# Layer-0 attention pipeline reworked from seven slots to six per sequence: row-max tiles packed into three steps, stages rescheduled

A Trainium2 kernel in raw Bass, reviewed for correctness before it was run.

## The reference

~~~python
import numpy as np
import jax
import jax.numpy as jnp
def _softmax(x, axis=-1):
    return jax.nn.softmax(x, axis=axis)
def _gelu(x):
    return jax.nn.gelu(x, approximate=True)
def _silu(x):
    return jax.nn.silu(x)
def _sigmoid(x):
    return jax.nn.sigmoid(x)
def _layernorm(x, axis=-1, eps=1e-05):
    m = jnp.mean(x, axis=axis, keepdims=True)
    v = jnp.var(x, axis=axis, keepdims=True)
    return (x - m) / jnp.sqrt(v + eps)
def _scatter_add(tgt, idx, src, axis=0):
    return tgt.at[idx].add(src)
def _segment_sum(src, seg, n):
    return jax.ops.segment_sum(src, seg, n)
kernel_name = 'mk_xattn_ffn_d2_seqx_r4_fed4ad'
def setup_inputs(seed: int=0):
    np.random.seed(seed)
    _w = jnp.asarray
    def _rec_inputs():
        import jax
        import jax.numpy as jnp
        _rk = jax.random.key(seed)
        x = 7.22e-05 + 1 * jax.random.normal(jax.random.fold_in(_rk, 1), (8, 112, 256), jnp.float32)
        _lenS = 112 - jax.random.randint(jax.random.fold_in(_rk, 7), (8,), 0, max(1, 112 // 4) + 1, jnp.int32)
        _lenS2 = 375 - jax.random.randint(jax.random.fold_in(_rk, 8), (8,), 0, max(1, 375 // 4) + 1, jnp.int32)
        _ctx_1024P = jax.random.normal(jax.random.fold_in(_rk, 11), (8, 16, 256), jnp.float32)
        _ctx_1024c = jax.random.dirichlet(jax.random.fold_in(_rk, 511), 0.3 * jnp.ones((16,), jnp.float32), (8, 375))
        _ctx_1024t = jnp.einsum('bsk,bkd->bsd', _ctx_1024c, _ctx_1024P)
        _ctx_1024t = _ctx_1024t * jax.lax.rsqrt(jnp.mean(jnp.square(_ctx_1024t)) + 1e-12) * 0.953939
        ctx_1024 = 4.13588e-05 + 0.999923 * (_ctx_1024t + 0.3 * jax.random.normal(jax.random.fold_in(_rk, 611), (8, 375, 256), jnp.float32))
        _validS = jnp.arange(112)[None, :] < _lenS[:, None]
        _validS2 = jnp.arange(375)[None, :] < _lenS2[:, None]
        _causal = jnp.tril(jnp.ones((112, 112), dtype=bool))
        mask_BxS2_ff1 = jnp.where(jnp.ones((8, 375), dtype=bool), 1.0, 0.0).astype(jnp.float32)
        return (x, ctx_1024, mask_BxS2_ff1)
    x, ctx_1024, mask_BxS2_ff1 = _rec_inputs()
    def _L0_xattn_setup():
        import jax, jax.numpy as jnp
        import numpy as np
        HEADS = 16
        D_MODEL = 256
        D_K = D_MODEL // HEADS
        key = jax.random.key(seed)
        ks = jax.random.split(key, 11)
        B, S, D = (4, 512, D_MODEL)
        q = jax.random.normal(ks[0], (B, S, D), dtype=jnp.float32)
        k = jax.random.normal(ks[1], (B, S, D), dtype=jnp.float32)
        v = jax.random.normal(ks[2], (B, S, D), dtype=jnp.float32)
        s = 1.0 / np.sqrt(D)
        Wq = jax.random.normal(ks[3], (D, D), dtype=jnp.float32) * s
        bq = jax.random.normal(ks[4], (D,), dtype=jnp.float32) * 0.01
        Wk = jax.random.normal(ks[5], (D, D), dtype=jnp.float32) * s
        bk = jax.random.normal(ks[6], (D,), dtype=jnp.float32) * 0.01
        Wv = jax.random.normal(ks[7], (D, D), dtype=jnp.float32) * s
        bv = jax.random.normal(ks[8], (D,), dtype=jnp.float32) * 0.01
        Wo = jax.random.normal(ks[9], (D, D), dtype=jnp.float32) * s
        bo = jax.random.normal(ks[10], (D,), dtype=jnp.float32) * 0.01
        return {'q': q, 'k': k, 'v': v, 'Wq': Wq, 'bq': bq, 'Wk': Wk, 'bk': bk, 'Wv': Wv, 'bv': bv, 'Wo': Wo, 'bo': bo}
    _L0_xattn_all = _L0_xattn_setup()
    _L0_xattn_in = {k: v for k, v in _L0_xattn_all.items() if k in ('Wq', 'bq', 'Wk', 'bk', 'Wv', 'bv', 'Wo', 'bo')}
    del _L0_xattn_all
    def _L0_ffn_setup():
        import jax, jax.numpy as jnp
        import numpy as np
        def _moe_forward(x, Wg, W1, b1, W2, b2):
            B, S, H = x.shape
            E = Wg.shape[1]
            tokens = x.reshape(-1, H)
            T = tokens.shape[0]
            C = -(-T // E)
            logits = tokens @ Wg
            gates = jax.nn.softmax(logits, axis=-1)
            idx = jnp.argmax(gates, axis=1)
            mask1 = jax.nn.one_hot(idx, E, dtype=gates.dtype)
            locations1 = jnp.cumsum(mask1, axis=0) - 1.0
            mask1 = mask1 * (locations1 < C).astype(gates.dtype)
            loc_s = jnp.sum(locations1 * mask1, axis=1).astype(jnp.int32)
            gates1 = jnp.sum(gates * mask1, axis=1)
            loc_oh = jax.nn.one_hot(loc_s, C, dtype=gates.dtype)
            dispatch = mask1[:, :, None] * loc_oh[:, None, :]
            combine = gates1[:, None, None] * dispatch
            expert_in = jnp.einsum('tec,th->ech', dispatch, tokens)
            hidden = jax.nn.relu(jnp.einsum('ech,ehf->ecf', expert_in, W1) + b1[:, None, :])
            expert_out = jnp.einsum('ecf,efh->ech', hidden, W2) + b2[:, None, :]
            out = jnp.einsum('tec,ech->th', combine, expert_out)
            return out.reshape(B, S, H)
        key = jax.random.key(seed)
        ks = jax.random.split(key, 6)
        B, S, H, F, E = (4, 512, 256, 1024, 8)
        x = jax.random.normal(ks[0], (B, S, H), dtype=jnp.float32)
        Wg = jax.random.normal(ks[1], (H, E), dtype=jnp.float32) * (1.0 / np.sqrt(H))
        W1 = jax.random.normal(ks[2], (E, H, F), dtype=jnp.float32) * (1.0 / np.sqrt(H))
        b1 = jnp.zeros((E, F), dtype=jnp.float32)
        W2 = jax.random.normal(ks[3], (E, F, H), dtype=jnp.float32) * (1.0 / np.sqrt(F))
        b2 = jnp.zeros((E, H), dtype=jnp.float32)
        return {'x': x, 'Wg': Wg, 'W1': W1, 'b1': b1, 'W2': W2, 'b2': b2}
    _L0_ffn_all = _L0_ffn_setup()
    _L0_ffn_in = {k: v for k, v in _L0_ffn_all.items() if k in ('Wg', 'W1', 'b1', 'W2', 'b2')}
    del _L0_ffn_all
    def _L1_xattn_setup():
        import jax, jax.numpy as jnp
        import numpy as np
        import math
        B, L, D, NUM_HEADS = (4, 512, 256, 16)
        HEAD_SIZE = D // NUM_HEADS
        key = jax.random.key(seed)
        ks = jax.random.split(key, 9)
        s = 1.0 / math.sqrt(D)
        return {'query_states': jax.random.normal(ks[0], (B, L, D), jnp.float32), 'key_states': jax.random.normal(ks[1], (B, L, D), jnp.float32), 'value_states': jax.random.normal(ks[2], (B, L, D), jnp.float32), 'attention_mask': jnp.ones((B, L), jnp.float32), 'Wq': jax.random.normal(ks[3], (D, D), jnp.float32) * s, 'bq': jnp.zeros((D,), jnp.float32), 'Wk': jax.random.normal(ks[4], (D, D), jnp.float32) * s, 'bk': jnp.zeros((D,), jnp.float32), 'Wv': jax.random.normal(ks[5], (D, D), jnp.float32) * s, 'bv': jnp.zeros((D,), jnp.float32)}
    _L1_xattn_all = _L1_xattn_setup()
    _L1_xattn_in = {k: v for k, v in _L1_xattn_all.items() if k in ('Wq', 'bq', 'Wk', 'bk', 'Wv', 'bv')}
    del _L1_xattn_all
    def _L1_ffn_setup():
        import jax, jax.numpy as jnp
        import numpy as np
        LORA_DIM = 16
        LORA_TOKEN_INDEX = 1
        B, S, D, H = (4, 512, 256, 1024)
        key = jax.random.key(seed)
        ks = jax.random.split(key, 6)
        x = jax.random.normal(ks[0], (B, S, D), dtype=jnp.float32)
        W1 = jax.random.normal(ks[1], (H, D), dtype=jnp.float32) * 0.02
        b1 = jnp.zeros((H,), dtype=jnp.float32)
        W2 = jax.random.normal(ks[2], (D, H), dtype=jnp.float32) * 0.02
        b2 = jnp.zeros((D,), dtype=jnp.float32)
        scale = jnp.asarray(0.001, dtype=jnp.float32)
        return {'x': x, 'W1': W1, 'b1': b1, 'W2': W2, 'b2': b2, 'scale': scale}
    _L1_ffn_all = _L1_ffn_setup()
    _L1_ffn_in = {k: v for k, v in _L1_ffn_all.items() if k in ('W1', 'b1', 'W2', 'b2', 'scale')}
    del _L1_ffn_all
    return {'x': x, 'ctx_1024': ctx_1024, 'mask_BxS2_ff1': mask_BxS2_ff1, 'L0_xattn_Wq': _L0_xattn_in['Wq'], 'L0_xattn_bq': _L0_xattn_in['bq'], 'L0_xattn_Wk': _L0_xattn_in['Wk'], 'L0_xattn_bk': _L0_xattn_in['bk'], 'L0_xattn_Wv': _L0_xattn_in['Wv'], 'L0_xattn_bv': _L0_xattn_in['bv'], 'L0_xattn_Wo': _L0_xattn_in['Wo'], 'L0_xattn_bo': _L0_xattn_in['bo'], 'L0_ffn_Wg': _L0_ffn_in['Wg'], 'L0_ffn_W1': _L0_ffn_in['W1'], 'L0_ffn_b1': _L0_ffn_in['b1'], 'L0_ffn_W2': _L0_ffn_in['W2'], 'L0_ffn_b2': _L0_ffn_in['b2'], 'L1_xattn_Wq': _L1_xattn_in['Wq'], 'L1_xattn_bq': _L1_xattn_in['bq'], 'L1_xattn_Wk': _L1_xattn_in['Wk'], 'L1_xattn_bk': _L1_xattn_in['bk'], 'L1_xattn_Wv': _L1_xattn_in['Wv'], 'L1_xattn_bv': _L1_xattn_in['bv'], 'L1_ffn_W1': _L1_ffn_in['W1'], 'L1_ffn_b1': _L1_ffn_in['b1'], 'L1_ffn_W2': _L1_ffn_in['W2'], 'L1_ffn_b2': _L1_ffn_in['b2'], 'L1_ffn_scale': _L1_ffn_in['scale']}
def reference(x, ctx_1024, mask_BxS2_ff1, L0_xattn_Wq, L0_xattn_bq, L0_xattn_Wk, L0_xattn_bk, L0_xattn_Wv, L0_xattn_bv, L0_xattn_Wo, L0_xattn_bo, L0_ffn_Wg, L0_ffn_W1, L0_ffn_b1, L0_ffn_W2, L0_ffn_b2, L1_xattn_Wq, L1_xattn_bq, L1_xattn_Wk, L1_xattn_bk, L1_xattn_Wv, L1_xattn_bv, L1_ffn_W1, L1_ffn_b1, L1_ffn_W2, L1_ffn_b2, L1_ffn_scale):
    import jax
    import jax.numpy as jnp
    def _L0_xattn_ref(q, k, v, Wq, bq, Wk, bk, Wv, bv, Wo, bo):
        import jax, jax.numpy as jnp
        import numpy as np
        HEADS = 16
        D_MODEL = 256
        D_K = D_MODEL // HEADS
        B, Sq, D = q.shape
        Sk = k.shape[1]
        q_ = (q @ Wq.T + bq).reshape(B, Sq, HEADS, D_K).transpose(0, 2, 1, 3)
        k_ = (k @ Wk.T + bk).reshape(B, Sk, HEADS, D_K).transpose(0, 2, 1, 3)
        v_ = (v @ Wv.T + bv).reshape(B, Sk, HEADS, D_K).transpose(0, 2, 1, 3)
        scores = jnp.einsum('bhqd,bhkd->bhqk', q_, k_) / jnp.sqrt(jnp.float32(D_K))
        attn = jax.nn.softmax(scores, axis=-1)
        ctx = jnp.einsum('bhqk,bhkd->bhqd', attn, v_)
        concat = ctx.transpose(0, 2, 1, 3).reshape(B, Sq, D)
        return concat @ Wo.T + bo
    def _L0_ffn_ref(x, Wg, W1, b1, W2, b2):
        import jax, jax.numpy as jnp
        import numpy as np
        def _moe_forward(x, Wg, W1, b1, W2, b2):
            B, S, H = x.shape
            E = Wg.shape[1]
            tokens = x.reshape(-1, H)
            T = tokens.shape[0]
            C = -(-T // E)
            logits = tokens @ Wg
            gates = jax.nn.softmax(logits, axis=-1)
            idx = jnp.argmax(gates, axis=1)
            mask1 = jax.nn.one_hot(idx, E, dtype=gates.dtype)
            locations1 = jnp.cumsum(mask1, axis=0) - 1.0
            mask1 = mask1 * (locations1 < C).astype(gates.dtype)
            loc_s = jnp.sum(locations1 * mask1, axis=1).astype(jnp.int32)
            gates1 = jnp.sum(gates * mask1, axis=1)
            loc_oh = jax.nn.one_hot(loc_s, C, dtype=gates.dtype)
            dispatch = mask1[:, :, None] * loc_oh[:, None, :]
            combine = gates1[:, None, None] * dispatch
            expert_in = jnp.einsum('tec,th->ech', dispatch, tokens)
            hidden = jax.nn.relu(jnp.einsum('ech,ehf->ecf', expert_in, W1) + b1[:, None, :])
            expert_out = jnp.einsum('ecf,efh->ech', hidden, W2) + b2[:, None, :]
            out = jnp.einsum('tec,ech->th', combine, expert_out)
            return out.reshape(B, S, H)
        return _moe_forward(x, Wg, W1, b1, W2, b2)
    def _L1_xattn_ref(query_states, key_states, value_states, attention_mask, Wq, bq, Wk, bk, Wv, bv):
        import jax, jax.numpy as jnp
        import numpy as np
        import math
        B, L, D, NUM_HEADS = (4, 512, 256, 16)
        HEAD_SIZE = D // NUM_HEADS
        q = jnp.einsum('bld,de->ble', query_states, Wq) + bq
        k = jnp.einsum('bld,de->ble', key_states, Wk) + bk
        v = jnp.einsum('bld,de->ble', value_states, Wv) + bv
        scores = jnp.einsum('bqd,bkd->bqk', q, k) / math.sqrt(HEAD_SIZE)
        scores = scores + (1.0 - attention_mask)[:, None, :] * -10000.0
        probs = jax.nn.softmax(scores, axis=-1)
        context = jnp.einsum('bqk,bkd->bqd', probs, v)
        return context
    def _L1_ffn_ref(x, W1, b1, W2, b2, scale):
        import jax, jax.numpy as jnp
        import numpy as np
        LORA_DIM = 16
        LORA_TOKEN_INDEX = 1
        B, S, D, H = (4, 512, 256, 1024)
        Bx, Sx, Dx = x.shape
        Hx = W1.shape[0]
        lt = jax.lax.dynamic_slice_in_dim(x, LORA_TOKEN_INDEX, LORA_DIM, axis=1)
        even = lt[:, ::2, :]
        odd = lt[:, 1::2, :]
        m1 = (even[:, :4, :, None] * odd[:, :4, None, :]).reshape(Bx, Hx, Dx)
        m2 = (even[:, 4:, :, None] * odd[:, 4:, None, :]).reshape(Bx, Dx, Hx)
        h = jnp.einsum('bsd,hd->bsh', x, W1) + scale * jnp.einsum('bsd,bhd->bsh', x, m1) + b1
        h = jax.nn.gelu(h, approximate=False)
        out = jnp.einsum('bsh,oh->bso', h, W2) + scale * jnp.einsum('bsh,boh->bso', h, m2) + b2
        return out
    x = x + _L0_xattn_ref(_layernorm(x, axis=-1), ctx_1024, ctx_1024, L0_xattn_Wq, L0_xattn_bq, L0_xattn_Wk, L0_xattn_bk, L0_xattn_Wv, L0_xattn_bv, L0_xattn_Wo, L0_xattn_bo)
    x = x + _L0_ffn_ref(_layernorm(x, axis=-1), L0_ffn_Wg, L0_ffn_W1, L0_ffn_b1, L0_ffn_W2, L0_ffn_b2)
    x = x + _L1_xattn_ref(_layernorm(x, axis=-1), ctx_1024, ctx_1024, mask_BxS2_ff1, L1_xattn_Wq, L1_xattn_bq, L1_xattn_Wk, L1_xattn_bk, L1_xattn_Wv, L1_xattn_bv)
    x = x + _L1_ffn_ref(_layernorm(x, axis=-1), L1_ffn_W1, L1_ffn_b1, L1_ffn_W2, L1_ffn_b2, L1_ffn_scale)
    return x
_drawn_inputs = setup_inputs
def setup_inputs(seed=0):
    import zlib
    import numpy as np
    out = dict(_drawn_inputs(seed))
    spreads = {'L0_ffn_b1': (0.0, 0.314),
     'L0_ffn_b2': (0.0, 0.1),
     'L1_xattn_bq': (0.0, 0.1),
     'L1_xattn_bk': (0.0, 0.8),
     'L1_xattn_bv': (0.0, 0.1),
     'L1_ffn_b1': (0.0, 0.36),
     'L1_ffn_b2': (0.0, 0.1)}
    factors = {'L0_xattn_bq': 4.812, 'L0_xattn_bk': 8.0}
    for name, (base, spread) in spreads.items():
        noise = np.random.default_rng([zlib.crc32(name.encode()), seed]).standard_normal(out[name].shape)
        drawn = base * np.exp(spread * noise) if base else spread * noise
        out[name] = jnp.asarray(drawn.astype(out[name].dtype))
    for name, factor in factors.items():
        out[name] = (out[name] * factor).astype(out[name].dtype)
    return out
~~~

## The kernel before

This version passed the check below.

Parts that the change does not touch are left out, as marked.

~~~python
from contextlib import ExitStack
import numpy as np
import concourse.bass as bass
from concourse import mybir
ALU = mybir.AluOpType
ACT = mybir.ActivationFunctionType
F32 = mybir.dt.float32
BF16 = mybir.dt.bfloat16
I32 = mybir.dt.int32
AX = mybir.AxisListType
P = 128
NB, S, D = 8, 112, 256
S2, KC = 375, 125
NKC = S2 // KC
DT = D // P
H, DK = 16, 16
E, F = 8, 1024
FT = F // P
CAP = NB * S // E
T = NB * S
EPS = 1e-5
PAIRS = 4
GROUPS = H // PAIRS
VW = DK + 1
RING = 4
SLOTS = 7
SCORE_STEPS = 3
SCORE_AT = {0: 0, 2: 1, 4: 2}
MAX_AT = {1: 0, 3: 1, 5: 2, 6: 3}
WEIGHTED_AT = {5: (0, 1, 2)}
WEIGHTED_LAST = {1: (0,), 3: (1,), 5: (2,)}
LOW, HIGH = 8, 9
HALVES = ((LOW, range(0, 2)), (HIGH, range(2, 4)))
PIPE = {
    0: [("NM1", 0), ("C1", 1), ("D5", 2), ("V0", -1)],
    1: [("C2", 1), ("C6", 2), ("K0", -2), ("D6", 2)],
    2: [("C3", 1)],
    3: [("V1", -1)],
    4: [("L2", 1), ("ND0", -1), ("K1", -2)],
    5: [],
    6: [("U", 0), ("NM0", -1), ("C4", 1), ("V2", -1), ("C5", 1), ("ND1", -1)],
}
FIRST_K = 1
QW, QCHUNKS, FIRST_Q = 2 * S, NB // 2, 1
Q_SLOTS = {(0, 2): "QX", (0, 3): "Q0", (1, 2): "Q1"}
GATHER_AHEAD = 2
AT_STEPS = NB + 5
FFN_AT = 9
NPAIR = NB // 2
FFN_STEPS = FFN_AT + 8
QS = 4
OQ = D // QS
def first_of(i):
    j = i - FFN_AT
    return {0: 0, 1: 1, 3: 2, 5: 3}.get(j)
def second_of(i):
    j = i - FFN_AT
    return {2: 0, 4: 1, 6: 2, 7: 3}.get(j)
CTX_FILL = {"C2": 1, "C3": 1, "C4": 2, "C6": 1}
CTX_AT = {(6, 1): 1, (6, 4): 1, (7, 0): 1, (7, 4): 2}
CTX_BEFORE_EXPERTS = 7
CTX_AFTER_FIRST_UP = 1
CTX_BEHIND_FOLD = 1
CTX_IN_SECOND = {0: 1, 1: 1}
CTX_BANKS = (2, 3, 6, 7)
ROW_PARTS = ((0, 1), (1, 2), (2, 4), (4, E))
PART_OF = [n for n, (lo, hi) in enumerate(ROW_PARTS) for _ in range(lo, hi)]
def steps():
    for i in range(-1, NB + 2):
        for u in range(SLOTS):
            yield i, u
def blocks_of(step):
    return [divmod(2 * step + x, NKC) for x in range(2)]
def extras(i, u):
    for stage, behind in PIPE[u]:
        first = FIRST_K if stage[0] == "K" else 0
        if first <= i - behind < NB:
            yield stage, i - behind
    if (i % 2, u) in Q_SLOTS and i >= 0 and i // 2 + 1 < QCHUNKS:
        yield Q_SLOTS[i % 2, u], i // 2 + 1
def weighted_in(i, u):
    return (WEIGHTED_LAST if i == NB - 1 else WEIGHTED_AT).get(u, ()) if 0 <= i < NB else ()
def combined_in(i):
    return {0: (1, 2), 4: (6, 7)}.get(i, (i + 2,) if i < 4 else ())
def norm_orders():
    moments = [(n, b) for n in (1, 2) for b in range(NB)] + [(3, 0)]
    rows = [(n, b) for n in (1, 2) for b in range(NB)]
    for i in range(AT_STEPS):
        moments += [(3, b) for b in combined_in(i)]
        rows += [(4, i - 5)] * (0 <= i - 5 < NB - 1)
        rows += [(3, i)] * (i < NB)
        moments += [(4, i - 4)] * (0 <= i - 4 < NB)
        rows += [(4, NB - 1)] * (i - 4 == NB - 1)
    return ({k: n + 1 for n, k in enumerate(moments)}, {k: n + 1 for n, k in enumerate(rows)})
MOMENTS, ROWS_DONE = norm_orders()
def build(nc, A):
    out = A["out"]
    with ExitStack() as ctx:
        def sb(name, shape, dt=F32):
            return ctx.enter_context(nc.sbuf_tensor(name, shape, dt))
        def sem(name):
            return ctx.enter_context(nc.semaphore(name))
        xg_dram = nc.dram_tensor("expert_in_dram", (2 * T, D), F32).ap()
        even_dram = nc.dram_tensor("even_rows_dram", (NB, 4, D), F32).ap()
        u_dram = nc.dram_tensor("x_by_odd_rows_dram", (NPAIR, 4, 2 * S), F32).ap()
        eo_dram = nc.dram_tensor("expert_out_dram", (T, D), F32).ap()
        ctxT = sb("ctxT", [P, DT, NB * S2])
        xres = sb("xres", [S, NB, D])
        xn = sb("xn", [S, NB, D])
        xT = sb("xT", [P, DT, T])
        w_in = sb("w_in", [P, 4, DT, D])
        ident = sb("ident", [P, P])
        identb = sb("identb", [P, P], BF16)
# ... lines 114 to 118 left out
        browL1 = sb("browL1", [S, 2, D])
        mv = sb("mv", [S, NB, 2])
        stats = sb("stats", [S, NB, 6])
        veps = sb("veps", [S, NB])
        rstd = sb("rstd", [S, NB])
        neghalf = sb("neghalf", [S, NB])
        ctxV = sb("ctxV", [P, NB * NKC, D])
        heads = sb("heads", [P, 3 * DT * S2 + DT * 2 * T + 2 * PAIRS * 4 * S])
        at = [0]
        def cut(region, n):
            a = at[0]
            at[0] += n
            assert at[0] <= region.shape[1], (at[0], region.shape)
            return region[:, a:a + n]
        kt = [cut(heads, DT * S2).rearrange("p (m k) -> p m k", m=DT) for _ in range(3)]
        qz = cut(heads, DT * 2 * T).rearrange("p (m a t) -> p m a t", m=DT, a=2)
        pT = [cut(heads, PAIRS * 4 * S).rearrange("p (j n) -> p j n", j=PAIRS) for _ in range(2)]
        def weights(b, step):
            return pT[step if b < NB - 1 else step % 2]
        at[0] = 0
        w_at1 = cut(heads, 2 * DT * D).rearrange("p (w k e) -> p w k e", w=2, k=DT)
        bq_wide = cut(heads, DT * S).rearrange("p (k s) -> p k s", k=DT)
        w1f = cut(heads, DT * F).rearrange("p (k f) -> p k f", k=DT)
        w2f = cut(heads, FT * D).rearrange("p (f o) -> p f o", f=FT)
        hid = [cut(heads, FT * S).rearrange("p (f s) -> p f s", f=FT) for _ in range(2)]
        evenq = cut(heads, NB * D).rearrange("p (b o) -> p b o", b=NB)
        odd2 = cut(heads, 2 * DT * 32).rearrange("p (n k j) -> p n k j", n=2, k=DT)
        wv_at1 = w_in[:, 0]
        vones = [sb(f"vones{n}", [P, NKC, H, VW]) for n in range(2)]
        ctxU = sb("ctxU", [P, 4 * S])
        cc = sb("cc", [S, D])
        ccT = sb("ccT", [P, DT, S])
        mneg = sb("mneg", [S, 2, H])
        mpieces = sb("mpieces", [S, DT, 2, P], BF16)
        maxT = sb("maxT", [P, DT, 2 * S], BF16)
        onesc = sb("onesc", [P, KC], BF16)
        blocks = sb("blocks", [P, P // DK])
        parity = sb("parity", [P, 2])
        bq_par = sb("bq_par", [P, DT, 2])
        rden = sb("rden", [S, H])
        tri = sb("tri", [S, S], BF16)
        onesb = sb("onesb", [S, S], BF16)
        em8 = sb("em8", [S, E])
        slot0 = sb("slot0", [S, E])
        spill = sb("spill", [S, NB])
        onehot = sb("onehot", [S, E], BF16)
        seen = sb("seen", [S, 2, E], BF16)
        lg = sb("lg", [S, E])
        ex = sb("ex", [S, E])
        small = sb("small", [S, 16])
        tmp8 = sb("tmp8", [S, 4, E])
        gate = sb("gate", [S, NB])
        idx_put = sb("idx_put", [S, NB], I32)
        idx_get = sb("idx_get", [S, NB], I32)
        ring = sb("ring", [P, RING, 2 * DT * F])
        w1e = [ring[:, n, 0:DT * F].rearrange("p (k f) -> p k f", k=DT) for n in range(RING)]
        w2e = [ring[:, n, DT * F:].rearrange("p (f o) -> p f o", f=FT) for n in range(RING)]
        pT.append(ring[:, RING - 1, 0:PAIRS * 4 * S].rearrange("p (j n) -> p j n", j=PAIRS))
        eo = [sb("eo0", [S, D]), cc]
        b2row = [sb(f"b2row{n}", [S, D]) for n in range(2)]
        late = ring[:, :, :].rearrange("p a n -> p (a n)")
        at[0] = 0
        wqk = cut(late, DT * D).rearrange("p (k e) -> p k e", k=DT)
        qk_bias = cut(late, 2 * DT)
        bqbk = cut(late, 1)
        qkT = [cut(late, DT * S).rearrange("p (k s) -> p k s", k=DT) for _ in range(2)]
        tq = [cut(late, 1) for _ in range(2)]
        maskr = cut(late, NB * S2).rearrange("p (b k) -> p b k", b=NB)
        assert at[0] <= ring.shape[2]
        sc = [cut(late, S2) for _ in range(2)]
        pr = [cut(late, S2) for _ in range(2)]
        pT1 = [cut(late, NKC * S).rearrange("p (c s) -> p c s", c=NKC) for _ in range(2)]
        sm1 = cut(late, 4 * NB).rearrange("p (b j) -> p b j", j=4)
# ... lines 192 to 198 left out
        ps = ctx.enter_context(nc.psum_tensor("ps", [P, 8, 512], F32))
        def bank(n):
            return ps[:, n, :]
        SPARE = (5, 6, 7)
        filled = [sem(f"bank{n}_filled") for n in range(8)] + [sem("low_tiles_filled"), sem("high_tiles_filled")]
        drained = [sem(f"bank{n}_drained") for n in range(8)] + [sem("low_tiles_drained"), sem("high_tiles_drained")]
        fills, drains = [0] * 10, [0] * 10
        place = {}
        def filled_at(key):
            n, c, _ = place[key]
            return filled[n], c
        def drained_at(key):
            n, _, c = place[key]
            return drained[n], c
        ld = {n: sem(f"loaded_{n}") for n in
              ("wq", "wk", "wv", "wo", "bias", "wg", "b1", "rows",
               "at1w", "at1rows", "ffnw", "mask", "ffnb1", "scale")}
        ld_ctx = [sem(f"loaded_ctx{b}") for b in range(NB)]
# ... lines 217 to 262 left out
        def _(pe):
            def open_bank(key, n, fill=1):
# ... lines 265 to 268 left out
                place[key] = (n, fills[n], drains[n])
                return bank(n)
            def read(key):
                pe.wait_ge(*drained_at(key))
            ring_bank = [0]
# ... lines 274 to 276 left out
            def transpose_x(key, b, n):
                o = open_bank((key, b), n)[:, 0:DT * S].rearrange("p (k s) -> p k s", k=DT)
                for k in range(DT):
                    mm = pe.transpose(o[:, k, :], xn[:, b, k * P:(k + 1) * P], ident[0:S, 0:S])
                mm.then_inc(filled[n], 1)
            def project_k(b, ms):
                pe.wait_ge(ld_ctx[b], 16)
                for m in ms:
                    n = next_bank(SPARE)
                    o = open_bank(("K", b, m), n)
                    for k in range(DT):
                        mm = pe.matmul(o[:, 0:S2], w_in[:, 1, k, m * P:(m + 1) * P],
                                       ctxT[:, k, b * S2:(b + 1) * S2], start=k == 0, stop=k == DT - 1)
                    mm.then_inc(filled[n], 1)
            def turn_x(c):
                pe.wait_ge(xn_ready, 2 * (c + 1))
                for b in (2 * c, 2 * c + 1):
                    transpose_x("XT1", b, next_bank(SPARE))
            def project_q(c, ms):
                for b in (2 * c, 2 * c + 1):
                    read(("XT1", b))
                for m in ms:
                    n = next_bank(SPARE)
                    o = open_bank(("Q", c, m), n)
                    for k in range(DT):
                        mm = pe.matmul(o[:, 0:QW], w_in[:, 0, k, m * P:(m + 1) * P],
                                       xT[:, k, c * QW:(c + 1) * QW], start=k == 0, stop=k == DT - 1)
                    mm.then_inc(filled[n], 1)
            def values(b, c):
                n = next_bank(SPARE)
                o = open_bank(("V", b, c), n)
                for k in range(DT):
                    mm = pe.matmul(o[0:KC, 0:D], ctxT[:, k, b * S2 + c * KC:b * S2 + (c + 1) * KC],
                                   w_in[:, 2, k, :], start=k == 0, stop=k == DT - 1)
                mm.then_inc(filled[n], 1)
            def open_tiles(key, half):
                if drains[half]:
                    pe.wait_ge(drained[half], drains[half])
                fills[half] += 1
                drains[half] += 1
                place[key + (half,)] = (half, fills[half], drains[half])
            pe.wait_ge(consts, 1)
            pe.wait_ge(ld["wk"], 16)
            project_k(0, [0])
            turn_x(0)
            project_k(0, [1])
            pe.wait_ge(ld["wq"], 16)
            project_q(0, range(DT))
            pe.wait_ge(ld["wv"], 16)
            def row_max(b, g):
                m, a = divmod(g, 2)
                read(("K", b, m))
                read(("Q", b // 2, m))
                for half, pair in HALVES:
                    open_tiles(("MX", b, g), half)
                    for j in pair:
                        rows = slice(32 * j, 32 * j + 32)
                        mm = pe.matmul(bank(j)[0:S, 0:S2], qz[rows, m, a, b * S:(b + 1) * S], kt[b % 3][rows, m, :],
                                       start=True, stop=True)
                    mm.then_inc(filled[half], 1)
            def scores(b, step):
                for m, _ in blocks_of(step):
                    read(("NM", b, m))
                for x, (m, c) in enumerate(blocks_of(step)):
                    for half, pair in HALVES:
                        if x == 0:
                            open_tiles(("ST", b, step), half)
                        for j in pair:
                            rows = slice(32 * j, 32 * j + 2)
                            pe.matmul(bank(j)[0:KC, x * QW:(x + 1) * QW], onesc[rows, :], maxT[rows, m, :],
                                      start=True, stop=False)
                    for half, pair in HALVES:
                        for j in pair:
                            rows = slice(32 * j, 32 * j + 32)
                            mm = pe.matmul(bank(j)[0:KC, x * QW:(x + 1) * QW].rearrange("p (a q) -> p a q", a=2),
                                           kt[b % 3][rows, m, c * KC:(c + 1) * KC], qz[rows, m, :, b * S:(b + 1) * S],
                                           start=False, stop=True)
                        if x == 1:
                            mm.then_inc(filled[half], 1)
            def weighted(b, step):
                if step == 0:
                    open_bank(("PV", b), 4, fill=0)
                    for chunk in range(NKC):
                        read(("V", b, chunk))
                for half, _ in HALVES:
                    read(("ST", b, step, half))
                for x, (m, c) in enumerate(blocks_of(step)):
                    for a in range(2):
                        g = 2 * m + a
                        for j in range(PAIRS):
                            mm = pe.matmul(bank(4)[32 * j:32 * j + VW, g * S:(g + 1) * S],
                                           vones[b % 2][0:KC, c, PAIRS * g + j, :],
                                           weights(b, step)[0:KC, j, x * QW + a * S:x * QW + (a + 1) * S],
                                           start=step == 0 and x == 0 and a == 0, stop=c == NKC - 1,
                                           skip_group_check=True)
                mm.then_inc(pv_units, 1)
            chunks_done = [0]
            def project_context(n, banks):
                for _ in range(n):
                    t = chunks_done[0]
                    chunks_done[0] += 1
                    b, c = divmod(t, NKC)
                    if t == 0:
                        pe.wait_ge(ld_wv_at1, 16)
                    if t == sum(CTX_AT.values()):
                        for half, _ in HALVES:
                            pe.wait_ge(drained[half], drains[half])
                    bk = next_bank(banks)
                    o = open_bank(("CV", t), bk)
                    for k in range(DT):
                        mm = pe.matmul(o[0:KC, 0:D], ctxT[:, k, b * S2 + c * KC:b * S2 + (c + 1) * KC],
                                       wv_at1[:, k, :], start=k == 0, stop=k == DT - 1)
                    mm.then_inc(filled[bk], 1)
            def post(stage, b):
                if b == NB - 1 and stage in CTX_FILL:
                    project_context(CTX_FILL[stage], range(4))
                if stage in ("V0", "V1", "V2"):
                    values(b, int(stage[1]))
                elif stage == "QX":
                    turn_x(b)
                elif stage in ("Q0", "Q1"):
                    project_q(b, [int(stage[1])])
                elif stage in ("K0", "K1"):
                    project_k(b, [int(stage[1])])
                elif stage in ("NM0", "NM1"):
# ... lines 402 to 405 left out
                    for a in range(2):
                        mm = pe.transpose(o[:, a * S:(a + 1) * S], mpieces[:, m, a, :], identb[0:S, 0:S])
                    mm.then_inc(filled[n], 1)
                elif stage == "C1":
                    read(("PV", b))
                    n = next_bank(SPARE)
                    o = open_bank(("C1", b), n)
                    for g in range(4):
                        mm = pe.transpose(o[0:S, g * P:(g + 1) * P], ctxU[:, g * S:(g + 1) * S], ident[:, :])
                    mm.then_inc(filled[n], 1)
                elif stage == "C2":
                    read(("C1", b))
                    n = next_bank(SPARE)
                    o = open_bank(("C2", b), n)[:, 0:DT * S].rearrange("p (k s) -> p k s", k=DT)
                    for k in range(DT):
                        mm = pe.transpose(o[:, k, :], cc[:, k * P:(k + 1) * P], ident[0:S, 0:S])
                    mm.then_inc(filled[n], 1)
                elif stage == "C3":
                    read(("C2", b))
                    n = next_bank(SPARE)
                    o = open_bank(("C3", b), n)
                    for k in range(DT):
                        mm = pe.matmul(o[0:S, 0:D], ccT[:, k, :], w_in[:, 3, k, :], start=k == 0, stop=k == DT - 1)
                    mm.then_inc(filled[n], 1)
                elif stage == "C4":
                    pe.wait_ge(xn_ready, NB + b + 1)
                    transpose_x("XT2", b, next_bank(SPARE))
                elif stage == "C5":
# ... lines 434 to 436 left out
                    for k in range(DT):
                        mm = pe.matmul(o[0:S, 0:E], xT[:, k, b * S:(b + 1) * S], wg[:, k, :],
                                       start=k == 0, stop=k == DT - 1)
                    mm.then_inc(filled[n], 1)
                elif stage == "C6":
                    if b == 0:
# ... lines 443 to 447 left out
                    pe.matmul(o[0:S, 0:E], onesb[:, :], seen[:, b % 2, :], start=False, stop=True)\
                      .then_inc(filled[n], 1)
            pe.wait_ge(ld["wo"], 16)
            pe.wait_ge(ld["wg"], 16)
# ... lines 452 to 467 left out
            def expert_up(e):
                read(("XE", e))
                pe.wait_ge(ld_ring[e % RING], 32 * (e // RING + 1))
                for half in range(2):
                    n = 2 * (e % 2) + half
                    o = open_bank(("UP", e, half), n)
                    for f in range(4):
                        ft = 4 * half + f
                        for k in range(DT):
                            mm = pe.matmul(o[:, f * S:(f + 1) * S], w1e[e % RING][:, k, ft * P:(ft + 1) * P],
                                           xT[:, k, e * S:(e + 1) * S], start=k == 0, stop=k == DT - 1)
                    mm.then_inc(filled[n], 1)
            def expert_down(e):
                n = 4 + e % 2
# ... lines 482 to 484 left out
                for ft in range(FT):
                    mm = pe.matmul(o[0:S, 0:D], hid[e % 2][:, ft, :], w2e[e % RING][:, ft, :],
                                   start=ft == 0, stop=ft == FT - 1)
                mm.then_inc(filled[n], 1)
            for e in range(E + 1):
                if e == 0:
# ... lines 491 to 502 left out
            for m in range(DT):
                for k in range(DT):
                    mm = pe.matmul(o[:, m * D:(m + 1) * D], w_at1[:, 0, k, m * P:(m + 1) * P], w_at1[:, 1, k, :],
                                   start=k == 0, stop=k == DT - 1)
            mm.then_inc(filled[0], 1)
            project_context(CTX_BEHIND_FOLD, CTX_BANKS)
            pe.wait_ge(bq_ready, 1)
# ... lines 510 to 515 left out
            for k in range(DT):
                mm = pe.matmul(o[0:S, 2 * DT:2 * DT + 1], bq_wide[:, k, :], bcol[:, 3, k:k + 1],
                               start=k == 0, stop=k == DT - 1)
            mm.then_inc(filled[1], 1)
            project_context(NB * NKC - chunks_done[0] - sum(CTX_IN_SECOND.values()), CTX_BANKS)
            def attend(stage, b):
# ... lines 522 to 525 left out
                elif stage == 1:
# ... lines 527 to 535 left out
                    for k in range(DT):
                        mm = pe.matmul(o[0:S, 2 * S:2 * S + 1], xT[:, k, b * S:(b + 1) * S],
                                       qk_bias[:, DT + k:DT + k + 1], start=k == 0, stop=k == DT - 1)
                    mm.then_inc(filled[1], 1)
                elif stage == 2:
                    read(("QK", b))
                    o = open_bank(("S1", b), 2 + s)
                    for k in range(DT):
                        mm = pe.matmul(o[0:S, 0:S2], qkT[s][:, k, :], ctxT[:, k, b * S2:(b + 1) * S2],
                                       start=k == 0, stop=k == DT - 1)
                    mm.then_inc(filled[2 + s], 1)
                elif stage == 3:
                    pe.wait_ge(exp_ready, b + 1)
                    o = open_bank(("PT", b), 4)
                    for c in range(NKC):
                        mm = pe.transpose(o[0:KC, c * S:(c + 1) * S], pr[s][0:S, c * KC:(c + 1) * KC],
                                          ident[0:S, 0:S])
                    mm.then_inc(filled[4], 1)
                elif stage == 4:
                    read(("PT", b))
# ... lines 556 to 558 left out
                    for c in range(NKC):
                        mm = pe.matmul(o[0:S, 0:D], pT1[s][0:KC, c, :], ctxV[0:KC, NKC * b + c, :],
                                       start=c == 0, stop=c == NKC - 1)
                    mm.then_inc(filled[6], 1)
                elif stage == 5:
                    pe.wait_ge(xn_ready, ROWS_DONE[4, b])
                    transpose_x("XT4", b, 7)
            def by_odd_rows(p):
# ... lines 567 to 570 left out
                for k in range(DT):
                    for x, b in enumerate((2 * p, 2 * p + 1)):
                        mm = pe.matmul(o[32 * x:32 * x + 4, 0:S], xT[:, k, b * S + 2:b * S + 10:2],
                                       xT[:, k, b * S:(b + 1) * S], start=k == 0, stop=k == DT - 1,
                                       skip_group_check=True)
                mm.then_inc(filled[n], 1)
            def first_layer(p):
                if p == 0:
# ... lines 579 to 581 left out
                for n in range(4):
                    o = open_bank(("F1", p, n), n)
                    for f in range(2):
                        ft = 2 * n + f
                        for k in range(DT):
                            mm = pe.matmul(o[:, f * 2 * S:(f + 1) * 2 * S], w1f[:, k, ft * P:(ft + 1) * P],
                                           xT[:, k, 2 * p * S:2 * (p + 1) * S], start=k == 0, stop=k == DT - 1)
                    mm.then_inc(filled[n], 1)
            def by_odd_of_hidden(p):
                s = p % 2
# ... lines 592 to 595 left out
                for k in range(DT):
                    for q in range(QS):
                        mm = pe.matmul(o[32 * q:32 * q + 32, 0:2 * S], odd2[:, s, k, :], gT[s][:, DT * q + k, :],
                                       start=k == 0, stop=k == DT - 1, skip_group_check=True)
                mm.then_inc(filled[n], 1)
            def second_layer(b):
                p, x = divmod(b, 2)
# ... lines 603 to 607 left out
            def second_low_rank(b):
# ... lines 609 to 612 left out
                pe.matmul(bank(n)[0:S, 0:D], vT[p % 2][:, x * S:(x + 1) * S], evenq[:, b, :],
                          start=False, stop=True).then_inc(filled[n], 1)
            for i in range(FFN_STEPS):
                for stage in (4, 2, 3, 1, 0):
# ... lines 617 to 641 left out
        def _(act):
            n_act = [0]
            def step(ins):
                n_act[0] += 1
                ins.then_inc(acts, 1)
                act.wait_ge(acts, n_act[0])
            def full(key):
                n = place[key][0]
                act.wait_ge(*filled_at(key))
# ... lines 651 to 656 left out
            act.dma_start(wg[:, :, :], A["L0_ffn_Wg"].rearrange("(k p) n -> p k n", p=P)).then_inc(ld["wg"], 16)
            act.dma_start(browL0[:, :], A["L0_xattn_bo"].partition_broadcast(S)).then_inc(ld["rows"], 16)
            act.dma_start(b1col[:, :, :], A["L0_ffn_b1"]).then_inc(ld["b1"], 16)
            act.dma_start(fb1col[:, :], A["L1_ffn_b1"]).then_inc(ld["ffnb1"], 16)
# ... lines 661 to 702 left out
            def post(stage, b):
                if stage == "U":
                    act.wait_ge(pv_units, SCORE_STEPS * (b + 1))
                    if b:
                        act.wait_ge(*filled_at(("C1", b - 1)))
                    act.activation(ctxU[:, :], bank(4)[:, 0:4 * S], ACT.Copy).then_inc(drained[4], 1)
                elif stage in ("V0", "V1", "V2"):
                    copy_v(b, int(stage[1]))
# ... lines 711 to 828 left out
            copy_context_values(CTX_BEHIND_FOLD)
            o, free = full("WQKB")
            act.activation(qk_bias[:, :], o[:, 0:2 * DT], ACT.Copy)
            act.activation(bqbk[0:S, :], o[0:S, 2 * DT:2 * DT + 1], ACT.Copy).then_inc(free, 1)
            copy_context_values(NB * NKC - chunks_done[0] - sum(CTX_IN_SECOND.values()))
            for i in range(FFN_STEPS):
# ... lines 835 to 837 left out
                copy_context_values(CTX_IN_SECOND.get(i, 0))
                if 0 <= i - 7 < NB and i % 2:
                    place_u((i - 7) // 2)
                if 0 <= i - 5 < NB - 1:
# ... lines 842 to 849 left out
        def _(v):
            n_dve = [0]
            def step(ins):
                n_dve[0] += 1
                ins.then_inc(dve, 1)
                v.wait_ge(dve, n_dve[0])
            def full(key):
                n = place[key][0]
                v.wait_ge(*filled_at(key))
                return None if n in (LOW, HIGH) else bank(n), drained[n]
            def drained_by_me(key):
                v.wait_ge(*drained_at(key))
            def moments(b):
                step(v.bn_stats(stats[:, b, :], xres[:, b, :]))
                step(v.bn_aggr(mv[:, b, :], stats[:, b, :]))
                v.tensor_scalar(veps[:, b:b + 1], mv[:, b, 1:2], EPS, None, ALU.add).then_inc(var_ready, 1)
            def normalise(norm, b):
                v.wait_ge(rstd_ready, MOMENTS[norm, b])
                v.tensor_scalar(xn[:, b, :], xres[:, b, :], mv[:, b, 0:1], rstd[:, b:b + 1],
                                ALU.subtract, ALU.mult).then_inc(xn_ready, 1)
            v.memset(neghalf[:, :], -0.5).then_inc(ones_ready, 1)
            v.memset(eo[0][:, :], 0.0).then_inc(ones_ready, 1)
            v.memset(vones[0][:, :, :, DK:VW], 1.0).then_inc(ones_ready, 1)
            v.memset(vones[1][:, :, :, DK:VW], 1.0).then_inc(ones_ready, 1)
            v.memset(bank(4)[:, :], 0.0).then_inc(ones_ready, 1)
            v.memset(seen[:, :, :], 0.0).then_inc(ones_ready, 1)
            v.memset(onesc[:, :], 1.0).then_inc(ones_ready, 1)
            v.memset(mpieces[:, :, :, :], 0.0).then_inc(ones_ready, 1)
            for n, group in enumerate((range(0, 2), range(2, NB))):
                v.wait_ge(ld_x[n], 16)
                for b in group:
                    moments(b)
                for b in group:
                    normalise(1, b)
                if n == 0:
                    v.wait_ge(parity_ready, 1)
                    step(v.tensor_reduce(parity[:, :], blocks[:, :].rearrange("p (j a) -> p a j", a=2), AX.X, ALU.add))
                    v.wait_ge(ld["bias"], 16)
                    v.tensor_tensor(bq_par[:, :, :], bcol[:, 0, :].unsqueeze(2).broadcast_to([P, DT, 2]),
                                    parity[:, :].unsqueeze(1).broadcast_to([P, DT, 2]), ALU.mult)\
                     .then_inc(bq_par_ready, 1)
            v.wait_ge(ones_ready, 8)
            def row_max(b, g):
                for half, pair in HALVES:
                    _, free = full(("MX", b, g, half))
                    v.tensor_reduce(mneg[:, b % 2, PAIRS * g + pair.start:PAIRS * g + pair.stop],
                                    ps[0:S, pair.start:pair.stop, 0:S2], AX.X, ALU.max, negate=True).then_inc(free, 1)
            def post(stage, b):
                if stage in ("ND0", "ND1"):
                    m = int(stage[2])
                    for half, _ in HALVES:
                        drained_by_me(("MX", b, 2 * m + 1, half))
                    if b:
                        v.wait_ge(*filled_at(("NM", b - 1, m)))
                    top = mneg[:, b % 2, 2 * PAIRS * m:2 * PAIRS * (m + 1)].rearrange("p (a j) -> p a j", a=2)
                    pieces = mpieces[:, m].rearrange("p a (j r) -> p a j r", j=PAIRS)
                    step(v.tensor_copy(pieces[:, :, :, 0], top))
                    v.tensor_tensor(pieces[:, :, :, 1], top, pieces[:, :, :, 0], ALU.subtract).then_inc(max_ready, 1)
                    v.wait_ge(max_ready, DT * b + m + 1)
                elif stage == "C1":
                    o, free = full(("C1", b))
                    o = o[0:S, :].rearrange("p (h w) -> p h w", h=H)
                    step(v.reciprocal(rden[:, :], o[:, :, DK]))
                    if b:
                        v.wait_ge(*filled_at(("C2", b - 1)))
                    v.tensor_tensor(cc[:, :].rearrange("p (h w) -> p h w", h=H), o[:, :, 0:DK],
                                    rden[:, :].unsqueeze(2).broadcast_to([S, H, DK]), ALU.mult)\
                     .then_inc(free, 1)
                elif stage == "C3":
                    o, free = full(("C3", b))
                    v.wait_ge(xbo_ready, NB)
                    v.tensor_tensor(xres[:, b, :], o[0:S, 0:D], xres[:, b, :], ALU.add).then_inc(free, 1)
                    drained_by_me(("C3", b))
                    moments(b)
                elif stage == "L2":
                    normalise(2, b)
                elif stage == "C5":
                    o, free = full(("LG", b))
                    if b:
                        v.wait_ge(esum_ready, b)
                    else:
                        v.wait_ge(consts, 2)
                    step(v.tensor_reduce(small[:, 7:8], o[0:S, 0:E], AX.X, ALU.max))
                    v.scalar_tensor_tensor(tmp8[:, 1, :], o[0:S, 0:E], small[:, 7:8], em8[:, :],
                                           ALU.is_equal, ALU.mult)
                    v.tensor_copy(lg[:, :], o[0:S, 0:E]).then_inc(free, 1)
                    v.tensor_scalar(small[:, 0:1], small[:, 7:8], -1.0, None, ALU.mult).then_inc(lg_ready, 1)
                elif stage == "D5":
                    v.wait_ge(lg_ready, b + 1)
                    step(v.tensor_reduce(small[:, 2:3], tmp8[:, 1, :], AX.X, ALU.min))
                    v.tensor_scalar(onehot[:, :], tmp8[:, 1, :], small[:, 2:3], None, ALU.is_equal)\
                     .then_inc(onehot_ready, 1)
                    v.wait_ge(onehot_ready, b + 1)
                    v.tensor_tensor(seen[:, (b + 1) % 2, :], seen[:, b % 2, :], onehot[:, :], ALU.add)
                    step(v.tensor_tensor(tmp8[:, 3, :], slot0[:, :], onehot[:, :], ALU.mult))
                    step(v.tensor_reduce(small[:, 8:9], tmp8[:, 3, :], AX.X, ALU.add))
                    step(v.tensor_tensor(small[:, 9:10], small[:, 8:9], spill[:, b:b + 1], ALU.subtract))
                elif stage == "C6":
                    o, free = full(("CUM", b))
                    v.tensor_tensor(tmp8[:, 0, :], o[0:S, 0:E], onehot[:, :], ALU.mult).then_inc(free, 1)
                    drained_by_me(("CUM", b))
                    step(v.tensor_reduce(small[:, 3:4], tmp8[:, 0, :], AX.X, ALU.add))
                elif stage == "D6":
                    v.tensor_tensor(small[:, 4:5], small[:, 3:4], small[:, 9:10], ALU.add)
                    step(v.tensor_scalar(small[:, 5:6], small[:, 3:4], float(CAP), None, ALU.is_le))
# ... lines 955 to 1071 left out
        def _(g):
# ... lines 1073 to 1102 left out
            g.iota(spill[:, :], pattern=[[S, NB]], base=T, channel_multiplier=1,
                   allow_small_or_imprecise_dtypes=True).then_inc(consts, 1)
            g.wait_ge(xn_ready, NB)
            g.wait_ge(ld["rows"], 16)
            for b in range(NB):
                g.tensor_tensor(xres[:, b, :], xres[:, b, :], browL0[:, :], ALU.add).then_inc(xbo_ready, 1)
# ... lines 1109 to 1149 left out
        def _(sp):
# ... lines 1151 to 1182 left out
            for e in range(RING - 1):
                wait_filled(("ST", e, 0, HIGH))
                load_expert(e)
            wait_filled(("Q", QCHUNKS - 1, DT - 1))
            sp.dma_start(wv_at1, kp_of("L1_xattn_Wv")).then_inc(ld_wv_at1, 16)
            sp.wait_ge(pv_units, SCORE_STEPS * (NB - 1))
# ... lines 1189 to 1246 left out
BIAS_COLUMNS = ("L0_xattn_bq", "L0_xattn_bk", "L1_xattn_bq", "L1_xattn_bk", "L0_xattn_bv")
BY_HEAD = ("L0_xattn_bq", "L0_xattn_bk")
HEAD_ROWS = np.arange(D).reshape(DT, 2, PAIRS, DK).transpose(0, 2, 1, 3).reshape(-1)
_INS = {
# ... lines 1251 to 1275 left out
def kernel(**inputs):
# ... lines 1277 to 1283 left out
    for name, lay in _INS.items():
        a = _np.ascontiguousarray(lay(given))
        arrays[f"in_{name}"] = a
        aps[name] = nc.dram_tensor(f"in_{name}", a.shape, _mybir.dt.from_np(a.dtype), kind="ExternalInput").ap()
    aps["out"] = nc.dram_tensor("out_dram", (NB, S, D), _mybir.dt.float32, kind="ExternalOutput").ap()
# ... lines 1289 to 1292 left out
~~~

## The change

The row-max pass used four tile fills of 375 columns per sequence, each leaving 137 columns of every PSUM bank unused. This version packs the four head groups into three fills of 500 columns. Groups 1 and 2 are split across two fills, and their partial maxima are joined with a `min` on the negated values held in `mneg` and `mpart`. With one step fewer, each sequence takes six slots instead of seven. The other stages, the query projections and the layer-1 context chunks are moved into the shorter schedule.

~~~diff
--- before.py
+++ after.py
@@ -22,28 +22,28 @@
 PAIRS = 4
 GROUPS = H // PAIRS
 VW = DK + 1
 RING = 4
-SLOTS = 7
+SLOTS = 6
 SCORE_STEPS = 3
 SCORE_AT = {0: 0, 2: 1, 4: 2}
-MAX_AT = {1: 0, 3: 1, 5: 2, 6: 3}
+MAX_AT = {1: 0, 3: 1, 5: 2}
+MAX_PARTS = (((0, 0, 375), (1, 0, 125)), ((1, 125, 375), (2, 0, 250)), ((3, 0, 375), (2, 250, 375)))
 WEIGHTED_AT = {5: (0, 1, 2)}
 WEIGHTED_LAST = {1: (0,), 3: (1,), 5: (2,)}
 LOW, HIGH = 8, 9
 HALVES = ((LOW, range(0, 2)), (HIGH, range(2, 4)))
 PIPE = {
-    0: [("NM1", 0), ("C1", 1), ("D5", 2), ("V0", -1)],
-    1: [("C2", 1), ("C6", 2), ("K0", -2), ("D6", 2)],
-    2: [("C3", 1)],
-    3: [("V1", -1)],
-    4: [("L2", 1), ("ND0", -1), ("K1", -2)],
-    5: [],
-    6: [("U", 0), ("NM0", -1), ("C4", 1), ("V2", -1), ("C5", 1), ("ND1", -1)],
+    0: [("U", 1), ("NM1", 0), ("C5", 2), ("C1", 1), ("D5", 2), ("V0", -1)],
+    1: [("C2", 1), ("K0", -2), ("C6", 2), ("D6", 2)],
+    2: [("C3", 1), ("V1", -1)],
+    3: [("L2", 1), ("ND0", -1), ("K1", -2)],
+    4: [("V2", -1), ("C4", 1), ("NM0", -1)],
+    5: [("ND1", -1)],
 }
 FIRST_K = 1
 QW, QCHUNKS, FIRST_Q = 2 * S, NB // 2, 1
-Q_SLOTS = {(0, 2): "QX", (0, 3): "Q0", (1, 2): "Q1"}
+Q_SLOTS = {(0, 1): "Q1", (0, 3): "Q0", (1, 3): "QX"}
 GATHER_AHEAD = 2
 AT_STEPS = NB + 5
 FFN_AT = 9
 NPAIR = NB // 2
@@ -56,10 +56,10 @@
 def second_of(i):
     j = i - FFN_AT
     return {2: 0, 4: 1, 6: 2, 7: 3}.get(j)
 CTX_FILL = {"C2": 1, "C3": 1, "C4": 2, "C6": 1}
-CTX_AT = {(6, 1): 1, (6, 4): 1, (7, 0): 1, (7, 4): 2}
-CTX_BEFORE_EXPERTS = 7
+CTX_AT = {(6, 1): 1, (6, 3): 2, (7, 0): 1, (7, 2): 1, (7, 4): 2}
+CTX_BEFORE_EXPERTS = 6
 CTX_AFTER_FIRST_UP = 1
 CTX_BEHIND_FOLD = 1
 CTX_IN_SECOND = {0: 1, 1: 1}
 CTX_BANKS = (2, 3, 6, 7)
@@ -75,10 +75,12 @@
     for stage, behind in PIPE[u]:
         first = FIRST_K if stage[0] == "K" else 0
         if first <= i - behind < NB:
             yield stage, i - behind
-    if (i % 2, u) in Q_SLOTS and i >= 0 and i // 2 + 1 < QCHUNKS:
-        yield Q_SLOTS[i % 2, u], i // 2 + 1
+    if (i, u) == (0, 0):
+        yield "QX", 1
+    if (i % 2, u) in Q_SLOTS and i >= 0 and (i + 3) // 2 < QCHUNKS:
+        yield Q_SLOTS[i % 2, u], (i + 3) // 2
 def weighted_in(i, u):
     return (WEIGHTED_LAST if i == NB - 1 else WEIGHTED_AT).get(u, ()) if 0 <= i < NB else ()
 def combined_in(i):
     return {0: (1, 2), 4: (6, 7)}.get(i, (i + 2,) if i < 4 else ())
@@ -148,8 +150,9 @@
         ctxU = sb("ctxU", [P, 4 * S])
         cc = sb("cc", [S, D])
         ccT = sb("ccT", [P, DT, S])
         mneg = sb("mneg", [S, 2, H])
+        mpart = sb("mpart", [S, 2, PAIRS])
         mpieces = sb("mpieces", [S, DT, 2, P], BF16)
         maxT = sb("maxT", [P, DT, 2 * S], BF16)
         onesc = sb("onesc", [P, KC], BF16)
         blocks = sb("blocks", [P, P // DK])
@@ -322,19 +325,24 @@
             project_k(0, [1])
             pe.wait_ge(ld["wq"], 16)
             project_q(0, range(DT))
             pe.wait_ge(ld["wv"], 16)
-            def row_max(b, g):
-                m, a = divmod(g, 2)
-                read(("K", b, m))
-                read(("Q", b // 2, m))
-                for half, pair in HALVES:
-                    open_tiles(("MX", b, g), half)
-                    for j in pair:
-                        rows = slice(32 * j, 32 * j + 32)
-                        mm = pe.matmul(bank(j)[0:S, 0:S2], qz[rows, m, a, b * S:(b + 1) * S], kt[b % 3][rows, m, :],
-                                       start=True, stop=True)
-                    mm.then_inc(filled[half], 1)
+            def row_max(b, step):
+                for g, _, _ in MAX_PARTS[step]:
+                    read(("K", b, g // 2))
+                    read(("Q", b // 2, g // 2))
+                for n, (g, lo, hi) in enumerate(MAX_PARTS[step]):
+                    m, a = divmod(g, 2)
+                    at = n * (MAX_PARTS[step][0][2] - MAX_PARTS[step][0][1])
+                    for half, pair in HALVES:
+                        if n == 0:
+                            open_tiles(("MX", b, step), half)
+                        for j in pair:
+                            rows = slice(32 * j, 32 * j + 32)
+                            mm = pe.matmul(bank(j)[0:S, at:at + hi - lo], qz[rows, m, a, b * S:(b + 1) * S],
+                                           kt[b % 3][rows, m, lo:hi], start=True, stop=True)
+                        if n == 1:
+                            mm.then_inc(filled[half], 1)
             def scores(b, step):
                 for m, _ in blocks_of(step):
                     read(("NM", b, m))
                 for x, (m, c) in enumerate(blocks_of(step)):
@@ -888,18 +896,27 @@
                     v.tensor_tensor(bq_par[:, :, :], bcol[:, 0, :].unsqueeze(2).broadcast_to([P, DT, 2]),
                                     parity[:, :].unsqueeze(1).broadcast_to([P, DT, 2]), ALU.mult)\
                      .then_inc(bq_par_ready, 1)
             v.wait_ge(ones_ready, 8)
-            def row_max(b, g):
+            def row_max(b, step):
                 for half, pair in HALVES:
-                    _, free = full(("MX", b, g, half))
-                    v.tensor_reduce(mneg[:, b % 2, PAIRS * g + pair.start:PAIRS * g + pair.stop],
-                                    ps[0:S, pair.start:pair.stop, 0:S2], AX.X, ALU.max, negate=True).then_inc(free, 1)
+                    _, free = full(("MX", b, step, half))
+                    js = slice(pair.start, pair.stop)
+                    if step == 1:
+                        top = mneg[:, b % 2, PAIRS:3 * PAIRS].rearrange("p (g j) -> p j g", j=PAIRS)[:, js, :]
+                        v.tensor_reduce(top, ps[0:S, js, 0:500].rearrange("p j (g k) -> p j g k", g=2), AX.X, ALU.max,
+                                        negate=True).then_inc(free, 1)
+                    else:
+                        top = mneg[:, b % 2, PAIRS * MAX_PARTS[step][0][0]:][:, js]
+                        v.tensor_reduce(mpart[:, step // 2, js], ps[0:S, js, 375:500], AX.X, ALU.max, negate=True)
+                        v.tensor_reduce(top, ps[0:S, js, 0:375], AX.X, ALU.max, negate=True).then_inc(free, 1)
             def post(stage, b):
                 if stage in ("ND0", "ND1"):
                     m = int(stage[2])
                     for half, _ in HALVES:
-                        drained_by_me(("MX", b, 2 * m + 1, half))
+                        drained_by_me(("MX", b, m + 1, half))
+                    split = mneg[:, b % 2, PAIRS * (m + 1):PAIRS * (m + 2)]
+                    step(v.tensor_tensor(split, split, mpart[:, m, :], ALU.min))
                     if b:
                         v.wait_ge(*filled_at(("NM", b - 1, m)))
                     top = mneg[:, b % 2, 2 * PAIRS * m:2 * PAIRS * (m + 1)].rearrange("p (a j) -> p a j", a=2)
                     pieces = mpieces[:, m].rearrange("p a (j r) -> p a j r", j=PAIRS)
~~~

## The check

The check is the build for the chip, then a run in the instruction-level simulator with its race detector on. The run must end, and the outputs must be finite and agree with the reference within bounds. The ways it can end:

A. it passes
B. a data race: two accesses to the same memory (SBUF, PSUM or DRAM) that nothing orders, a PSUM bank conflict among them
C. a semaphore race: a wait that different increments can meet, or an increment or clear that is not ordered with a wait and can change what the wait sees
D. deadlock or hang: instructions wait on each other for ever, whether the build finds the cycle, the simulator stops, or the run times out
E. NaN or inf turns up in an output or on the way
F. wrong values: finite, but they differ from the reference by more than the check allows
G. a read of memory that was never written or still holds another tile's data, or an access out of bounds
H. the build refuses the kernel: no space, an operand or instruction that the hardware rules do not allow, or a check of the builder such as low-precision accumulation
I. the chip stops the program with an error

## The review, before the run

**Packed row max, PE side.** `at` is 375, 250 and 375 for steps 0, 1 and 2, so each fill ends at column 500 of 512. Bank `j` is written only by row group `j`. Both matmuls into a bank use `start=True`. The Trainium skill's PSUM page says this clears written-bits, not data, and each group is already closed, so the first columns survive. `open_tiles` runs at `n == 0` and `then_inc(filled[half], 1)` at `n == 1`: one fill per open. Safe.

**Packed row max, DVE side.** Step 0 gives group 0 and `mpart[:, 0]` (group 1, keys 0–125). Step 1 gives groups 1 and 2 through the `p j g` view. Step 2 gives group 3 and `mpart[:, 1]` (group 2, keys 250–375). `ND0` merges group 1 and `ND1` group 2, and `min` is right for negated maxima. Only the second reduce of steps 0 and 2 increments `free`. DVE is FIFO, and `tmp8[:, 1, :]` already relies on that between C5 and D5. One drain per fill. Safe.

**mpart with one copy.** The next sequence's step 0 follows `ND0` on the same engine, and `step(...)` waits for the merge. Safe.

**Order of dependencies.**
- `K1` of sequence i+1 is issued at (i-1, 3); step 1 needs it at (i, 3).
- `NM0` at slot 4 and `NM1` at slot 0 precede the scores that read them.
- `U(b)` at (b+1, 0) precedes `C1(b)` and the next `PV` fill of bank 4.
- `C4(b)` at (b+1, 4) precedes `C5(b)` at (b+2, 0), which precedes `D5(b)`.
- The last C5, D5, C6 and D6 fall at i=9, inside `range(-1, NB + 2)`.

Every dependency visible here points backwards, so no cycle was found.

**Context chunks.** `CTX_AT` sums to 7 and the fills add 5. The guard at `t == sum(CTX_AT.values())` therefore still falls on the first chunk put in banks 0–3. The remainder is computed from `chunks_done`. Safe.

**Query projections and `w_in[:, 0]`.** This place deserves the least trust. `Q_SLOTS` is now `{(0, 1): "Q1", (0, 3): "Q0", (1, 3): "QX"}` with chunk `(i + 3) // 2`:
- i=0: QX 1 at slot 0, Q1 of chunk 1 at slot 1, Q0 of chunk 1 at slot 3.
- i=2: Q1 of chunk 2 at slot 1, Q0 at slot 3.
- i=3: QX 3 at slot 3.
- i=4: Q1 of chunk 3 at slot 1, Q0 of chunk 3 at slot 3.

The order of the two halves is thus reversed. Before, Q0 ran at (even, 3) and Q1 at (odd, 2), so Q1 of chunk 3 was the last reader of the layer-0 query weights.

SP still relies on the old order: `wait_filled(("Q", QCHUNKS - 1, DT - 1))`, then `sp.dma_start(wv_at1, kp_of("L1_xattn_Wv"))`. Since `wv_at1 = w_in[:, 0]`, that DMA overwrites the whole query weight.

The wait names Q(3, 1), now filled at (4, 1). Q(3, 0) is issued at (4, 3) and reads `w_in[:, 0, k, m * P:(m + 1) * P]` with m=0. Between the two, PE runs scores step 1, row-max step 1 and several stages.

Nothing else holds the DMA back. The preceding waits in SP's loop end at `("ST", 2, 0, HIGH)`, in iteration 2. PE first waits on `ld_wv_at1` at (6, 1). The DMA write and the PE read of the same SBUF bytes are therefore unordered. If the data lands early, queries of sequences 6 and 7 for heads of m=0 use layer-1 value weights and come out finite but wrong. The race detector should object first. The wait would have to name `("Q", QCHUNKS - 1, 0)`.

**Operands.** Four-dimensional reduce input, strided `[S, 2, 2]` output, in-place `min` with both inputs from partition 0: nothing to refuse.

A 4%, B 86%, C 2%, D 3%, E 0.5%, F 3%, G 0.5%, H 1%, I 0%.

Forecast: B

## The result

The version failed with a data race.

~~~text
RaceCondition: Single-core race (core 0)
READ(w_in) without proper synchronization with prior op WRITE(w_in) that updates loaded_at1_wv to 16, but this READ only waited on loaded_at1_wv >= 0. The prior op is SDMA packets on HWDGE queue of SP (qSPDynamicHW) engines 0,1,2,3,4,5,6,7,8,9,10,11,12,13,14,15 (#22 on engine 0).
Prior Instruction I-4896 :  SP DMACopy wait:S[bank7_filled]>=25 out=[dt.float32@w_in_set:[[2048, 128], [256, 2], [1, 256]]] in=[dt.float32@in_L1_xattn_Wv_set:[[256, 128], [32768, 2], [1, 256]]] queue=qSPDynamicHW mode=Copy oob_is_err=True cce_op=AluOpType.bypass single_packet=False ant_dge_precooked=True  update:S[loaded_at1_wv]+=16
Current Instruction I-1107 :  PE Matmult wait:S[bank5_drained]>=25 out=[dt.float32@ps_set+2560:[[4096, 128], [1, 224]]] in=[dt.float32@xT_set+672:[[1792, 128], [1, 224]], dt.float32@w_in_set:[[2048, 128], [1, 128]]] start_tensor_calc=True stop_tensor_calc=False tile_size=(128, 128) tile_position=(0, 0) 
~~~

## The repair

A later version passed the same check. Against the failing version:

~~~diff
--- before.py
+++ after.py
@@ -1194,19 +1194,19 @@
             sp.dma_start(xg_dram[0:T].rearrange("(e c) d -> c e d", e=E),
                          eo[0][:, :].unsqueeze(1).broadcast_to([S, E, D])).then_inc(zeroed, 16)
             for b in range(2):
                 load_b2(b)
             for r, name in enumerate(("L1_xattn_bv", "L1_ffn_b2")):
                 sp.dma_start(browL1[:, r, :], A[name].partition_broadcast(S)).then_inc(ld["at1rows"], 16)
             for e in range(RING - 1):
                 wait_filled(("ST", e, 0, HIGH))
                 load_expert(e)
-            wait_filled(("Q", QCHUNKS - 1, DT - 1))
+            wait_filled(("Q", QCHUNKS - 1, 0))
             sp.dma_start(wv_at1, kp_of("L1_xattn_Wv")).then_inc(ld_wv_at1, 16)
             sp.wait_ge(pv_units, SCORE_STEPS * (NB - 1))
             load_expert(RING - 1)
             wait_filled(("ST", NB - 1, SCORE_STEPS - 1, HIGH))
             for r, name in enumerate(("L1_xattn_Wq", "L1_xattn_Wk")):
                 sp.dma_start(w_at1[:, r, :, :], kp_of(name)).then_inc(ld["at1w"], 16)
             sp.wait_ge(put, 16 * NB)
             for n, (lo, hi) in enumerate(ROW_PARTS):
                 sp.dma_start(xn[:, lo:hi, :], xg_dram[0:T].rearrange("(e c) d -> c e d", e=E)[:, lo:hi, :])\
~~~

## Why

**The fault.** The query weights of layer 0 lie in `w_in[:, 0]`, and `wv_at1 = w_in[:, 0]` reuses the same bytes for the layer-1 value weights. SP guards the reuse with one wait:

`wait_filled(("Q", QCHUNKS - 1, DT - 1))`
`sp.dma_start(wv_at1, kp_of("L1_xattn_Wv")).then_inc(ld_wv_at1, 16)`

With `QCHUNKS` = 4 and `DT` = 2, the wait names Q(3, 1). That is enough only if Q(3, 1) is the last matmul group to read the query weights.

Before the change it was. Under the old `Q_SLOTS` and `i // 2 + 1`, chunk 3 had QX at (4, 2), Q0 at (4, 3) and Q1 at (5, 2).

The new table, `{(0, 1): "Q1", (0, 3): "Q0", (1, 3): "QX"}` with `(i + 3) // 2`, gives chunk 3 QX at (3, 3), Q1 at (4, 1) and Q0 at (4, 3). The halves have changed places, and Q(3, 0) is now the last reader. The SP line was not touched.

**How the message arises.** Code order on PE is Q(3, 1), other work, then Q(3, 0). SP may start the DMA as soon as Q(3, 1) is filled. The first PE wait on `ld_wv_at1` is inside `project_context` at `t == 0`, and `CTX_AT` first calls for a context chunk at (6, 1). Nothing therefore orders the DMA's write and Q(3, 0)'s read.

The operands in the message fit this exactly:

- The DMA writes `w_in` from offset 0 as `[256, 2], [1, 256]`, which is all of `w_in[:, 0]`. The wait printed with it is `S[bank7_filled]>=25`.
- The matmul writes `ps_set+2560`. Since 2560 / 512 = 5, that is bank 5, so it is not the fill the DMA waited for.
- It reads `xT_set+672`. With `QW` = 224, 672 = 3 · 224, so this is chunk 3 with k = 0.
- It reads `w_in` from offset 0, 128 columns wide, which is k = 0 and m = 0. With `start_tensor_calc=True`, it is the first matmul of Q(3, 0).

The wait printed with it is `S[bank5_drained]>=25`, the wait for a free bank. That wait says nothing about the DMA, hence "only waited on loaded_at1_wv >= 0".

**The repair.** One line changes: the wait becomes `wait_filled(("Q", QCHUNKS - 1, 0))`. This is a cure and does not merely silence the check. The increment sits on the last matmul of Q(3, 0), and PE runs its matmuls in program order, so Q(3, 1) and every earlier chunk have also finished reading. The DMA then starts after the last read. The reader of the new weights was already covered by `pe.wait_ge(ld_wv_at1, 16)`.

The packed row max, `mpart`, the moved `U` and `C5`, and the `CTX_AT` numbers have no part in this fault. They are unchanged in the repair, and that version passed.

**What is not settled.** The message lists the write as the prior operation. It does not show which bytes had landed when the matmul read them, or how far the outputs would have been off. The body of `wait_filled` is left out above; the tool's `S[bank7_filled]>=25` shows what it became.

## On a chip

Yes, it can do harm on a chip: if the DMA's data lands before Q(3, 0) has read its weights, the m = 0 half of the queries of sequences 6 and 7 is formed wholly or partly from layer-1 value weights, finite but wrong. This rests on the code, where no wait joins the two, and on the Trainium skill's architecture overview, which says engines run independently and that unsynchronised access to the same memory is a real hazard. How often the DMA would win is not run.

## The review in hindsight

The forecast was right and named the line. The deciding step was listing the query projections per iteration under the new `Q_SLOTS` and noticing that "The order of the two halves is thus reversed". It then looked for whoever depended on the old order and found SP's wait on `DT - 1` in front of a DMA into `w_in[:, 0]`. It also checked that neither SP's earlier waits nor PE's wait at (6, 1) closes the gap, and it proposed the key that the repair uses.

There is one small flaw. The list skips QX of chunk 2 at (1, 3), which does not matter. It also places row-max step 1 between the two projections; that step shares slot 3 with Q0, and the order inside a slot is decided in lines left out above. Scores step 1, C3 and V1 in slot 2 are enough to make the gap real.

## What to carry to other kernels

When a schedule table is reordered, search for every wait that names one item as a stand-in for "the last use", and recompute which item is last. Such a wait can sit on another engine and outside the diff, as SP's wait did here. For a buffer reused under a second name, list all readers of the old contents, engine by engine, and check that each has completed before the overwriting DMA starts; a wait on the last reader of one engine says nothing about readers on another that this engine had not waited for, directly or through other engines.
